# A change to a kernel

A Trainium2 kernel in raw Bass. Each change is traced through the code before it is run; then its result is given, and at the end why.

## The inputs

The reference program's inputs, by name, type and shape:

~~~text
L0_attn_a_resid: float32 [4, 1024, 256]
L0_attn_a_norm_w: float32 [256]
L0_attn_a_skip_w: float32 [512, 256]
L0_attn_a_in_w: float32 [512, 256]
L0_attn_a_conv_w: float32 [512, 4]
L0_attn_a_conv_b: float32 [512]
L0_attn_a_wd1: float32 [128, 512]
L0_attn_a_wd2: float32 [512, 128]
L0_attn_a_wd2_b: float32 [512]
L0_attn_a_wB: float32 [16, 512]
L0_attn_a_wC: float32 [16, 512]
L0_attn_a_A_log: float32 [512, 16]
L0_attn_a_W_D: float32 [512]
L0_attn_a_out_w: float32 [256, 512]
L0_attn_b_Wq: float32 [256, 256]
L0_attn_b_Wk: float32 [256, 256]
L0_attn_b_Wv: float32 [256, 256]
L0_attn_b_Wu: float32 [256, 256]
L0_attn_b_Wo: float32 [256, 256]
L0_ffn_W_q: float32 [256, 128]
L0_ffn_keys: float32 [2, 64, 64]
L0_ffn_down_embed: float32 [512, 256]
L0_ffn_up_embed: float32 [512, 256]
L0_ffn_gate_w: float32 [256, 1024]
L0_ffn_up_w: float32 [256, 1024]
L0_ffn_down_w: float32 [1024, 256]
~~~

## The kernel

This version passes the check below. Parts that the changes do not touch are left out, as marked.

~~~python
from contextlib import ExitStack
import numpy as np
import concourse.bass as bass
from concourse import mybir
FP32 = mybir.dt.float32
FP32R = mybir.dt.float32r
BF16 = mybir.dt.bfloat16
ALU = mybir.AluOpType
ACT = mybir.ActivationFunctionType
AX = mybir.AxisListType
P = 128
BATCH, SEQ, D = 4, 1024, 256
TOKENS = BATCH * SEQ
CHUNK = 512
CHUNKS = TOKENS // CHUNK
TILES = CHUNK // P
KD = D // P
E, N, R, TAPS = 512, 16, 128, 4
KE = E // P
EPS = 1e-5
EXP_LN_SET = "natural_log_exp_and_others"
def need(eng, sem, value):
    if isinstance(value, int) and value <= 0:
        return
    eng.wait_ge(sem, value)
class Chain:
    def __init__(self, eng, sem):
        self.eng, self.sem, self.base, self.k = eng, sem, 0, 0
# ... lines 29 to 35 left out
    def leave(self, times):
        assert self.k == self.steps, f"{self.k} links in the loop's body"
        self.base, self.k = self.outer + times * self.steps, 0
def in_time(ap):
    return ap.rearrange("x (b p h) -> x b h p", b=2, h=2)
PASSES = 2
PE_E = KE // PASSES
# ... lines 43 to 50 stand in the diff
            return ctx.enter_context(nc.sbuf_tensor("m_" + name, shape, dt))
        def sem(name):
            return ctx.enter_context(nc.semaphore("m_" + name))
        def ps(name, shape):
# ... lines 55 to 57 left out
        wd1 = shared.late[:, :].rearrange("p (e r) -> p e r", e=KE)
        wd2 = sb("wd2", [P, E])
        wbc = sb("wbc", [P, KE, P])
        outw = sb("outw", [P, KE, D])
        normw = sb("normw", [P, KD])
        convw = sb("convw", [P, KE, TAPS])
        convb = sb("convb", [P, KE])
        wd2b = sb("wd2b", [P, KE])
        wskip = sb("wskip", [P, KE])
        taps = shared.turned[:, 0:KE * TAPS * P].rearrange("p (e t w) -> p e t w", e=KE, t=TAPS)
# ... lines 68 to 74 stand in the diff
        nothing = sb("nothing", [P, KE, TAPS - 1])
        pause = sb("pause", [P, 2])
        stats = sb("stats", [P, TILES, 6])
# ... lines 78 to 84 left out
        xin = shared.turned[:, KE * TAPS * P:].rearrange("p (e t) -> p e t", e=KE)
# ... lines 86 to 89 left out
        gate = [blocks(shared.even[:, 1, :]), sb("gate", [P, TILES, E])[:, :, :]]
        delta = [blocks(shared.even[:, 2, :]), blocks(shared.high[:, 3, :])]
        dx = [blocks(shared.even[:, 3, :]), blocks(shared.high[:, 2, :])]
# ... lines 93 to 100 stand in the diff
        y = ps("y", [P, TILES, PE_E * P])
        psB, job = ps("psB", [P, CHUNK]), ps("job", [P, 2, CHUNK])
        dA = ps("dA", [P, A_RING, CHUNK])
# ... lines 104 to 109 left out
                                                                       "low_full"))
        off_ready = sem("off_ready")
        w_q, w_ffn, keyz_clear, hi_ready = sem("w_q"), sem("w_ffn"), sem("keyz_clear"), sem("hi_ready")
# ... lines 113 to 119 stand in the diff
        gate_ready, gate_done = sem("gate_ready"), sem("gate_done")
        dve_own, act_own, pool_own = sem("dve_own"), sem("act_own"), sem("pool_own")
        halves = y[:, :, :].rearrange("p (a t) e -> p a (t e)", a=2)
        banks = [job[:, 0, :], job[:, 1, :], halves[:, 0, :], halves[:, 1, :]]
        full = [sem(f"bank{i}_full") for i in range(4)]
        free = [sem(f"bank{i}_free") for i in range(4)]
        HEAD_JOBS = {"turn0": 0, "turn1": 1, "in0": 2, "in1": 3, "in2": 0, "in3": 1, "low": 2, "bc": 3, "dt0": 0,
# ... lines 127 to 163 stand in the diff
        PLACE, taken = {}, [0, 0, 0, 0]
        for k, jobs in enumerate((HEAD_JOBS, NEXT_JOBS)):
# ... lines 166 to 169 left out
        main = [job for M in range(ALL_UNITS) for job in parts_of(PE_AT, M) if job[0][-1] != "+" and job not in PLACE]
        for i, which in enumerate(main + [("out0", CHUNKS - 1), ("out1", CHUNKS - 1)]):
            PLACE[which] = i % 2, taken[i % 2]
            taken[i % 2] += 1
        LAST_BACK = {"back2": psB[:, :], "back3": dA[:, 0, :]}
        def bank(name, k):
            return banks[PLACE[name, k][0]]
        def wait_full(eng, name, k):
            b, i = PLACE[name, k]
            eng.wait_ge(full[b], i + 1)
        def wait_freed(eng, name, k):
            b, i = PLACE[name, k]
            eng.wait_ge(free[b], i + 1)
        def free_of(name, k):
            return free[PLACE[name, k][0]]
        def token_rows(k, i):
            return res[:, :, :].rearrange("p (s h) d -> p s (h d)", h=2)[:, 2 * k + i, :]
# ... lines 187 to 198 stand in the diff
            x_v = dram["x"].rearrange("b (s p h) d -> p (b s) (h d)", p=P, h=2)
            res_v = res[:, :, :].rearrange("p (s h) d -> p s (h d)", h=2)
# ... lines 201 to 210 left out
            for k in range(4):
                sp.dma_start(wbc[:, :, 32 * k:32 * k + N], dram["wB"]).then_inc(w_mid, 16)
                sp.dma_start(wbc[:, :, 32 * k + N:32 * k + 2 * N], dram["wC"]).then_inc(w_mid, 16)
# ... lines 214 to 217 left out
            for M in range(ALL_UNITS):
                c, q, p, n = place(M)
                if M % UNITS == 0:
# ... lines 221 to 238 stand in the diff
                        sp.dma_start(shared.keyz[64 * t:64 * (t + 1), :, t, :], dram["keys"]).then_inc(w_ffn, 16)
                if FETCH <= M < FETCH + PARTS:
                    i, at = (M - FETCH) // KE, slice(CHUNK * ((M - FETCH) % KE), CHUNK * ((M - FETCH) % KE + 1))
                    sp.dma_start(shared.even[:, i, at], dram["ffn_w"][:, i, at]).then_inc(w_ffn, 16)
                need(sp, hc_ready, M - C_RING + 1)
                sp.dma_start(C[:, M % C_RING, :],
                             bc_rows[q, N + n:N + n + 1, :].to_broadcast([P, CHUNK])).then_inc(C_ready[M % C_RING], 16)
        @block.gpsimd
        def _(pool):
# ... lines 248 to 257 left out
            def factors(k):
# ... lines 259 to 268 left out
                pool.tensor_tensor(sc[:, q, 5:7, :], sc[:, q, 2:4, :],
                                   off[:, q, :].unsqueeze(1).to_broadcast([P, 2, TILES]),
                                   ALU.mult).then_inc(factors_ready, 1)
            def times_x(k, e):
                wait_freed(pool, f"dt{e}", k)
                pool.tensor_tensor(dx[k % 2][:, e, :], delta[k % 2][:, e, :], xs[k % 2][:, e, :],
# ... lines 275 to 286 stand in the diff
            pool.memset(pick32[:, :], 0.0)
            own.link(pool.memset(ident[:, :], 0.0))
            own.link(pool.affine_select(out=ident[:, :], in_=ident[:, :], compare_op=ALU.not_equal, fill=1.0,
                                        base=0, pattern=[[-1, P]], channel_multiplier=1))
            for row in (0, 64):
                own.link(pool.affine_select(out=pick32[:, :], in_=pick32[:, :], compare_op=ALU.not_equal, fill=1.0,
                                            base=-row, pattern=[[-1, 2 * N]], channel_multiplier=1))
            pool.memset(pause[:, 1:2], 0.0).then_inc(const_ready, 1)
            factors(0)
# ... lines 296 to 301 left out
            pool.tensor_tensor(skip[:, :, :], ident[:, :].unsqueeze(1).to_broadcast([P, KE, P]),
                               wskip[:, :].unsqueeze(2).to_broadcast([P, KE, P]), ALU.mult).then_inc(taps_ready, 1)
            factors(1)
            pool.wait_ge(dx_ready, PE_E)
            for M in range(ALL_UNITS):
# ... lines 307 to 310 left out
                pool.wait_ge(scan_done, PE_E * (M + 1))
                if q == 0:
                    pool.tensor_copy(carry[:, pair(p), n], u[:, :, CHUNK - 1]).then_inc(carry_ready, 1)
                    pool.wait_ge(carry_ready, UNITS * (c // 2) + N * p + n + 1)
                if M < ALL_UNITS - 1:
                    pool.wait_ge(C_ready[M % C_RING], 16 * (M // C_RING + 1))
# ... lines 317 to 334 left out
        def _(pe):
            def take(name, k):
                b, i = PLACE[name, k]
                need(pe, free[b], i)
                return banks[b]
# ... lines 340 to 345 left out
            def part(name, k):
# ... lines 347 to 357 left out
                elif name == "query":
                    for turned in ("turn0", "turn1"):
                        wait_freed(pe, turned, k)
                    pe.wait_ge(w_q, 16)
                    last = mm(take(name, k), [(shared.wq[:, d, :], rnT[:, d, :]) for d in range(KD)])
                elif name[:2] == "in":
                    e = int(name[2]) * P
                    if e == 0:
                        wait_freed(pe, "turn0", k)
                        wait_freed(pe, "turn1", k)
                    last = mm(take(name, k), [(inw[:, d, e:e + P], rnT[:, d, :]) for d in range(KD)])
# ... lines 369 to 374 stand in the diff
                        pe.wait_ge(taps_ready, e + 1)
                        wait_freed(pe, f"in{e}", k)
                        out = take(name, k)
# ... lines 378 to 380 left out
                elif name in ("low", "bc"):
                    w = wd1 if name == "low" else wbc
                    if not more:
                        pe.wait_ge(xs_ready, KE * (k + 1))
                        out = take(name, k)
# ... lines 386 to 393 left out
                elif name[:2] == "dl":
                    e = int(name[2])
                    pe.wait_ge(ln_ready, KE * k + e + 1)
# ... lines 397 to 399 left out
                elif name == "bl":
                    pe.wait_ge(rows_ready, k + 1)
# ... lines 402 to 404 left out
                elif name[:4] == "back":
                    e = int(name[4])
                    pe.wait_ge(gate_done, PASSES * k + e // PE_E + 1)
# ... lines 408 to 411 left out
                elif name[:3] == "out":
                    i = int(name[3])
                    if not more:
                        if i == 0:
                            wait_freed(pe, "back3", k)
                        out = take(name, k)
                        pe.wait_ge(x_ready, k + 1)
                    h = int(more)
                    nc.tensor.matmul(out[:, h * D:(h + 1) * D], ident[:, :],
                                     token_rows(k, i)[:, h * D:(h + 1) * D], start=True, stop=False)
                    for e in range(KE):
                        last = nc.tensor.matmul(out[:, h * D:(h + 1) * D], in_time(gated[:, e, :])[:, i, h, :],
                                                outw[:, e, :], start=False, stop=e == KE - 1)
                if more or name[:2] not in ("cv", "lo", "bc", "ou"):
                    last.then_inc(full[PLACE[name, k][0]], 1)
            def spread_B(M):
# ... lines 428 to 436 stand in the diff
                    need(pe, gate_done, M // N)
                    for t in range(TILES):
                        for j in range(PE_E):
                            e = PE_E * p + j
                            nc.tensor.matmul(y[:, t, j * P:(j + 1) * P], xs[q][:, e, t * P:(t + 1) * P], skip[:, e, :],
                                             start=t % 2 == 0 and j == 0, stop=False, skip_group_check=True)
                if M < ALL_UNITS - 1:
# ... lines 444 to 451 left out
                last.then_inc(nsum_done, 1)
            def last_out(i, p):
                if p == 0:
                    wait_freed(pe, "back1", CHUNKS - 1)
# ... lines 456 to 483 left out
            spread_B(1)
            part("dt3", 0)
# ... lines 486 to 495 stand in the diff
                        pe.wait_ge(free[b], HEAD_TAKEN[b])
                if M == ALL_UNITS - 1:
                    last_out(0, 0)
                if M >= 2:
                    nsum(M - 2)
            nsum(ALL_UNITS - 2)
# ... lines 502 to 508 stand in the diff
                for t in range(TILES):
                    last = nc.tensor.transpose(out[:, t * P:(t + 1) * P], gate[1][:, t, e * P:(e + 1) * P], ident[:, :])
# ... lines 511 to 515 left out
        def _(act):
# ... lines 517 to 519 left out
            def part(name, k):
                q = k % 2
                if name == "norm":
                    act.wait_ge(factors_ready, k + 1)
                    for j in range(TILES):
                        t = tile_of(k, j)
                        scale = sc[:, q, 3, j:j + 1] if k < CHUNKS else norms.inv[:, t, :]
# ... lines 527 to 529 left out
                elif name == "double":
                    act.wait_ge(factors_ready, k + 1)
                    for j in range(TILES):
                        x = res[:, TILES * k + j, :]
                        last = nc.scalar.activation(x, x, ACT.Identity, bias=sc[:, q, 5, j:j + 1],
                                                    scale=sc[:, q, 4, j:j + 1])
                    last.then_inc(x_ready, 1)
                elif name[:4] == "turn" and k >= CHUNKS:
# ... lines 538 to 540 left out
                    if ASKED[k] == 0:
                        last = nc.scalar.activation(shared.zs[:, 0, d, :], bank(name, k), ACT.Copy)
                    last.then_inc(free_of(name, k), 1)
                elif name == "query":
                    wait_full(act, name, k)
                    nc.scalar.activation(in_time(shared.QT[:, ASKED[k], :]),
                                         bank(name, k).rearrange("x (b h p) -> x b h p", b=2, h=2),
                                         ACT.Copy).then_inc(free_of(name, k), 1)
                elif name[:4] == "high":
                    i = int(name[4])
                    act.wait_ge(w_ffn, 16 * (2 + PARTS))
# ... lines 552 to 558 stand in the diff
                    nc.scalar.activation(shared.weights[0][:, i, :], shared.even[:, i, :],
                                         ACT.Copy).then_inc(hi_ready, 1)
                elif name[:4] == "turn":
                    d = int(name[4])
                    if d == 1:
# ... lines 564 to 568 left out
                        elif k > 1:
                            wait_full(act, "cv3", k - 1)
                        nc.scalar.activation(xin[:, :, 0:TAPS - 1], edge, ACT.Copy)
                    wait_full(act, name, k)
                    nc.scalar.activation(in_time(rnT[:, d, :]),
                                         bank(name, k).rearrange("x (b h p) -> x b h p", b=2, h=2), ACT.Copy,
                                         scale=normw[:, d:d + 1]).then_inc(free_of(name, k), 1)
                elif name[:2] == "in":
                    wait_full(act, name, k)
                    e, ps = int(name[2]), bank(name, k)
                    last = nc.scalar.activation(xin[:, e, TAPS - 1:], ps, ACT.Copy)
                    if k > 0:
                        last.then_inc(free_of(name, k), 1)
                    else:
                        nc.scalar.activation(ps, ps, ACT.Identity, bias=convb[:, e:e + 1],
                                             scale=convw[:, e, TAPS - 1:TAPS]).then_inc(conv_in, 1)
                elif name[:2] == "cv":
                    e = int(name[2])
                    wait_full(act, name, k)
                    nc.scalar.activation(xs[q][:, e, :], bank(name, k), ACT.Identity,
                                         bias=convb[:, e:e + 1]).then_inc(free_of(name, k), 1)
                elif name[:2] == "sk":
                    wait_full(act, name, k)
                    nc.scalar.activation(gate[q][:, int(name[2]), :], bank(name, k),
                                         ACT.Copy).then_inc(free_of(name, k), 1)
                elif name[:2] == "dl":
                    e = int(name[2])
                    act.wait_ge(delta_full, KE * (k - 1) + e + 1)
                    nc.scalar.activation(delta[q][:, e, :], bank(f"dt{e}", k),
                                         ACT.Copy).then_inc(free_of(f"dt{e}", k), 1)
                elif name == "bl":
                    act.wait_ge(low_full, k)
                    nc.scalar.activation(stack[64:, q, :], bank("bc", k)[64:, :],
                                         ACT.Copy).then_inc(free_of("bc", k), 1)
                elif name[:3] == "out":
                    wait_full(act, name, k)
                    nc.scalar.activation(token_rows(k, int(name[3])), bank(name, k),
                                         ACT.Copy).then_inc(free_of(name, k), 1)
                elif name == "sum":
# ... lines 608 to 613 left out
                    for j in range(TILES):
                        last = nc.scalar.activation(scratch(k, j), res[:, tile_of(k, j), :], ACT.Copy,
                                                    accum_out=total[:, q, j:j + 1])
                    own.link(last)
                    nc.scalar.activation(off[:, q, :], total[:, q, :], ACT.Copy, scale=-1.0 / D).then_inc(off_ready, 1)
                elif name == "square":
# ... lines 620 to 622 left out
                                                    bias=off[:, q, j:j + 1], accum_out=squares[:, q, j:j + 1])
                    last.then_inc(stats_ready, 1)
                elif name[:4] == "back":
# ... lines 626 to 631 stand in the diff
                elif name == "bc":
                    wait_full(act, name, k)
                    nc.scalar.activation(stack[:, q, :], bank(name, k), ACT.Copy).then_inc(high_ready, 1)
                    need(act, rows_out, 16 * k)
                    nc.scalar.activation(rows[:, :], bank(name, k)[0:2 * N, :], ACT.Copy).then_inc(rows_ready, 1)
                elif name[:2] == "dt":
                    e, ps = int(name[2]), bank(name, k)
# ... lines 639 to 647 left out
            def silu_x(k):
# ... lines 649 to 651 left out
                nc.scalar.activation(x, x, ACT.Silu).then_inc(xs_ready, KE)
# ... lines 653 to 661 left out
            def decay(s):
                c, q, p, n = place(s // PE_E)
                e = PE_E * p + s % PE_E
# ... lines 665 to 672 stand in the diff
            own.link(nc.scalar.activation(negA[:, :, :], negA[:, :, :], ACT.Copy, scale=-1.0))
            act.wait_ge(const_ready, 1)
            nc.scalar.activation(pick[:, :], pick32[:, :], ACT.Copy)
            nc.scalar.activation(minus[:, :], ident[:, :], ACT.Copy, scale=-1.0)
            nc.scalar.preload_act_table(ACT.Silu)
            part("norm", 0)
            act.wait_ge(w_in, 32)
            act.wait_ge(w_conv, 64)
            part("turn0", 0)
            part("turn1", 0)
# ... lines 683 to 692 left out
            for s in range(A_RING):
                decay(s)
            part("sk0", 0)
            part("sk1", 0)
            decay(A_RING)
            part("sk2", 0)
            part("sk3", 0)
            part("norm", 1)
            for M in range(ALL_UNITS):
# ... lines 702 to 707 stand in the diff
                    part("double", M // 8)
                if M == FIRST_GATE:
                    silu_gate(0)
                    nc.scalar.preload_act_table_set(EXP_LN_SET)
                for name, k in parts_of(ACT_AT, M):
                    if name[:4] == "silu" and (name, k) != ("silu_g", 0):
                        (silu_x if name == "silu_x" else silu_gate)(k)
                        nc.scalar.preload_act_table_set(EXP_LN_SET)
                    elif name[:4] == "silu":
# ... lines 717 to 721 left out
            for i, (name, out) in enumerate(LAST_BACK.items()):
                act.wait_ge(last_full, i + 1)
                nc.scalar.activation(gated[:, int(name[4]), :], out, ACT.Copy).then_inc(last_free, 1)
            nc.scalar.preload_act_table(ACT.Silu)
        @block.vector
        def _(dve):
            own = Chain(dve, dve_own)
            def part(name, k):
# ... lines 730 to 738 left out
                elif name[:2] == "in":
                    e, ps = int(name[2]), bank(name, k)
# ... lines 741 to 745 left out
                    nc.vector.scalar_tensor_tensor(xs[q][:, e, :], xin[:, e, t:t + CHUNK], convw[:, e, t:t + 1], ps,
                                                   ALU.mult, ALU.add).then_inc(free_of(name, k), 1)
                elif name == "bc":
# ... lines 749 to 752 left out
                    dve.wait_ge(rows_ready, k + 1)
                    nc.vector.memset(pause[:, 0:1], 0.0).then_inc(free_of(name, k), 1)
                elif name[:2] == "dt":
                    e = int(name[2])
                    dve.wait_ge(ln_ready, KE * k + e + 1)
                    nc.vector.tensor_tensor(delta[q][:, e, :], bank(name, k), work[:, e % 2, :],
                                            ALU.add).then_inc(free_of(name, k), 1)
                elif name[:4] == "gate":
                    p = int(name[4])
                    dve.wait_ge(nsum_done, UNITS * k + N * (p + 1))
                    dve.wait_ge(gate_ready, k + 1)
                    g = gate[q][:, :, PE_E * P * p:PE_E * P * (p + 1)]
                    nc.vector.tensor_tensor(g, g, y[:, :, :], ALU.mult).then_inc(gate_done, 1)
                elif name[:3] == "out":
# ... lines 767 to 769 left out
                    nc.vector.tensor_tensor(x, x, bank(name, k), ALU.add).then_inc(free_of(name, k), 1)
            def mult(M):
# ... lines 772 to 778 stand in the diff
                                        ALU.mult).then_inc(mult_done, 1)
            def scan(M, j):
# ... lines 781 to 795 stand in the diff
            dve.wait_ge(x_second, 16)
            part("stats", 1)
# ... lines 798 to 801 left out
            for e in range(PE_E):
                part(f"dt{e}", 0)
                wait_freed(dve, f"dt{e}", 0)
                dve.wait_ge(xs_ready, e + 1)
# ... lines 806 to 812 stand in the diff
                if M in (1, 2):
                    part(f"dt{M + 1}", 0)
                for name, k in parts_of(DVE_AT, M):
                    part(name, k)
            M = ALL_UNITS - 1
            dve.wait_ge(C_ready[M % C_RING], 16 * (M // C_RING + 1))
            dve.wait_ge(scan_done, PE_E * ALL_UNITS)
            u = U[:, M % U_RING, :, :]
            nc.vector.tensor_tensor(u, u, C[:, M % C_RING, :].unsqueeze(1).to_broadcast([P, PE_E, CHUNK]),
                                    ALU.mult).then_inc(last_product, 1)
            part("gate1", CHUNKS - 1)
            wait_full(dve, "query", CHUNKS + len(ASKED) - 1)
# ... lines 825 to 836 left out
PIECES = 4
# ... lines 838 to 854 left out
        self.ident = sb("ident", [P, P])
# ... lines 856 to 872 left out
        last = nc.vector.bn_stats(stats[:, j, :], res[:, TILES * c + j, :])
# ... lines 874 to 876 left out
        last = nc.vector.bn_aggr(mv4[:, j, :], stats[:, j, :])
# ... lines 878 to 880 left out
def ffn(nc, res, dram, name, shared, between, norms, first, out=None):
    TURNED = {1: 6, 3: 7} if first else {1: 5, 3: 6, 4: 7}
# ... lines 883 to 895 left out
    with ctx:
        def sb(what, shape, dt=FP32):
            return ctx.enter_context(nc.sbuf_tensor(f"{name}_{what}", shape, dt))
        def sem(what):
            return ctx.enter_context(nc.semaphore(f"{name}_{what}"))
        def ps(what, shape):
            return ctx.enter_context(nc.psum_tensor(f"{name}_{what}", shape, FP32))
        keyz, ident, wq, QT = shared.keyz, shared.ident, shared.wq, shared.QT
# ... lines 904 to 1109 left out
        def _(act):
            pairs = QT[:, :, :].rearrange("x (t s) (u w) -> x t (s u) w", t=2, u=2)
            def prepare(c, asked):
                if asked is not None:
                    act.wait_ge(QT_ready, asked)
                nc.scalar.activation(qs[:, :, :], pairs[:, :, c, :], ACT.Copy).then_inc(qs_ready, 1)
            def high_z(c):
                act.wait_ge(turn_full, c)
                nc.scalar.activation(z[0][:, :, :], psX[:, :, :], ACT.Copy).then_inc(zhi_ready, 1)
            def keep(k, ps):
                nc.scalar.activation(in_time(QT[:, k, :]), ps.rearrange("x (b h p) -> x b h p", b=2, h=2),
                                     ACT.Copy).then_inc(QT_ready, 1)
            def high(c, i):
                act.wait_ge(u_free, KM * c + i + 3)
                nc.scalar.activation(H[0][:, i, :], prod[:, i % 2, :], ACT.Copy).then_inc(hi_ready, 1)
            def chunk(c, more):
                for i in range(KM):
# ... lines 1127 to 1131 left out
                    if i == 0:
                        act.wait_ge(route_full, c + 1)
                        nc.scalar.activation(Rt[:, :, :, :, :].rearrange("p b t h k -> p (b t h k)"), psX[:, 0, :],
                                             ACT.Copy).then_inc(Rt_ready, 1)
                    if i == 2 and turns(c):
                        act.wait_ge(turnq_full, turned_in(c) + 1)
                        nc.scalar.activation(zT, psX[:, :, :], ACT.Copy).then_inc(zT_ready, 1)
                    if i == 3:
                        act.wait_ge(dif_ready, c + 1)
                        nc.scalar.activation(ex[:, :, :], ex[:, :, :], ACT.Exp).then_inc(exp_ready, 1)
# ... lines 1142 to 1147 left out
                    if i == 6 and first and not more:
                        act.wait_ge(ws_whole, 16)
                        whole = shared.turned[:, 2 * KD * 2 * D:2 * KD * 4 * D].rearrange("p (k w) -> p k w", k=KD)
                        nc.scalar.activation(shared.ws[:, 0, :, :], whole, ACT.Copy).then_inc(ws_high, 1)
                high(c, KM - 1)
                if first and not more:
                    for half, ps in enumerate((psX, psG)):
                        act.wait_ge(next_turned, half + 1)
                        nc.scalar.activation(between.z[:, 0, :, half * CHUNK:(half + 1) * CHUNK], ps[:, :, :],
                                             ACT.Copy).then_inc(next_high, 1)
# ... lines 1158 to 1169 left out
        def _(dve):
# ... lines 1171 to 1235 left out
            def product(c, i):
                dve.wait_ge(g_free, KM * c + i + 3)
                dve.wait_ge(u_full, KM * c + i + 1)
                dve.wait_ge(lo_ready, KM * c + i + 1)
                nc.vector.tensor_tensor(prod[:, i % 2, :], psU[:, i % 2, :], sil[:, i % 2, :],
                                        ALU.mult).then_inc(u_free, 1)
# ... lines 1242 to 1325 left out
SEQ_TILES = SEQ // P
Q_SCALE = 0.25
def attention(nc, res, dram, norms, shared, between):
    ctx = ExitStack()
    with ctx:
        def sb(what, shape, dt=FP32):
            return ctx.enter_context(nc.sbuf_tensor("a_" + what, shape, dt))
        def sem(what):
            return ctx.enter_context(nc.semaphore("a_" + what))
        def ps(what, shape):
# ... lines 1336 to 1339 left out
        ident = shared.ident
# ... lines 1341 to 1350 left out
        square = sb("square", [P, SEQ_TILES, D])
# ... lines 1352 to 1541 left out
        def _(act):
            def turned(n, half):
                for k in range(KD):
                    act.wait_ge(turn_full, KD * (HALVES * n + half) + k + 1)
                    nc.scalar.activation(z[0][:, k, half * CHUNK:(half + 1) * CHUNK], (ring, acc)[half][:, k, :],
                                         ACT.Copy).then_inc(z_high, 1)
            def keys_values(first):
                for j in range(SEQ_TILES):
                    act.wait_ge(ring_full, first + j + 1)
                    nc.scalar.activation(kv[:, j, 0:D], ring[:, j % 2, 0:D], ACT.Relu, scale=Q_SCALE)
                    nc.scalar.activation(kv[:, j, D:], ring[:, j % 2, D:], ACT.Copy).then_inc(ring_free, 1)
            def queries(first):
                for half in range(HALVES):
                    for g in range(KD):
                        i = KD * half + g
                        act.wait_ge(ring_full, first + i + 1)
                        nc.scalar.activation(qT[:, g, half * CHUNK:(half + 1) * CHUNK], ring[:, i % 2, :], ACT.Relu,
                                             scale=Q_SCALE).then_inc(ring_free, 1)
            def heads_out(b, half):
                for t in range(TILES * half, TILES * (half + 1)):
                    act.wait_ge(ou_full, SEQ_TILES * b + t + 1)
                    nc.scalar.activation(square[:, t, :], ou[:, t % TILES, 0:D], ACT.Square).then_inc(square_ready, 1)
                    nc.scalar.activation(su[:, t, :], ou[:, t % TILES, D:], ACT.Silu).then_inc(su_ready, 1)
            def back(first):
                for i in range(2):
                    act.wait_ge(ring_full, first + i + 1)
                    nc.scalar.activation(ogT[:, 2 * i:2 * i + 2, :].rearrange("p h d -> p (h d)"), ring[:, i, :],
                                         ACT.Copy).then_inc(ring_free, 1)
# ... lines 1570 to 1582 left out
            nc.scalar.activation(shared.zs[:, 0, :, :], acc[:, :, :], ACT.Copy).then_inc(z_high, 1)
# ... lines 1584 to 1588 left out
            nc.scalar.activation(rinv[:, late, :], rinv[:, late, :], ACT.Exp, scale=-0.5).then_inc(root_ready, 1)
# ... lines 1590 to 1597 left out
        def _(dve):
# ... lines 1599 to 1637 left out
            def scale(b, half):
# ... lines 1639 to 1721 left out
        def sb(name, shape, dt=FP32):
            return ctx.enter_context(nc.sbuf_tensor(name, shape, dt))
# ... lines 1724 to 1772 left out
~~~

## The check

Each version is built for the chip and then run in the instruction-level simulator with its race detector on. The run must end, and the outputs must be finite and agree with the reference within bounds. A version can fail by a data race, a semaphore race, a deadlock, NaN or inf, wrong values, a read of memory that it has not written, or a refusal by the build. The simulator fills memory that was never written with NaN and refuses most reads of bytes that still belong to an earlier tile.

## Change 1, to the kernel above

~~~diff
--- before.py
+++ after.py
@@ -43,8 +43,9 @@
 UNITS = PASSES * N
 ALL_UNITS = CHUNKS * UNITS
 def mamba(nc, res, dram, shared, norms):
-    U_RING, C_RING, A_RING, B_RING = 6, 8, 3, 2
-    ON_POOL, AHEAD = ((3, 7, 10, 14), (4, 9, 14), (3, 7, 11, 14), (3, 6, 10, 14)), 3
+    U_RING, C_RING, A_RING = 6, 3, 3
+    ON_POOL, AHEAD, B_AHEAD = [((3, 7, 10, 14), (4, 9, 14))] + [((3, 7, 14), (6, 9, 12)), ((3, 7, 14), (6, 11))] * 4, 3, 2
+    TURNED, TURN_AHEAD = [((), ())] + [((5, 9, 12), (1, 3, 15))] * (CHUNKS - 1), 2
     ctx = ExitStack()
     with ctx:
         def sb(name, shape, dt=FP32):
@@ -68,7 +69,6 @@
         skip = sb("skip", [P, KE, P])
         negA = sb("negA", [P, KE, N])
         ident = shared.ident
-        pick32 = sb("pick32", [P, 2 * N])
         pick = sb("pick", [P, 2 * N], FP32R)
         minus = sb("minus", [P, P], FP32R)
         mhalf = sb("mhalf", [P, 2, TILES])
@@ -93,8 +93,12 @@
         gated = sb("gated", [P, KE, CHUNK])
         stack = sb("stack", [P, 2, CHUNK], FP32R)
         U = sb("U", [P, U_RING, PE_E, CHUNK])
+        pick32 = U[:, 0, 0, 0:2 * N]
         C = sb("C", [P, C_RING, CHUNK])
-        B = sb("B", [P, B_RING, CHUNK])
+        B = sb("B", [P, CHUNK])
+        dxT = sb("dxT", [P, KE, TILES, P])
+        BT = sb("BT", [P, TILES, N])
+        dAT = sb("dAT", [P, PE_E, CHUNK])
         rows = sb("rows", [2 * N, CHUNK])
         bc_rows = nc.dram_tensor("bc_rows", (2, 2 * N, CHUNK), FP32, kind="Internal").ap()
         carry = sb("carry", [P, KE, N])
@@ -113,7 +117,8 @@
         last_full, last_free, last_product = sem("last_full"), sem("last_free"), sem("last_product")
         high_ready, ln_ready, dx_ready = sem("high_ready"), sem("ln_ready"), sem("dx_ready")
         B_full, rows_ready, rows_out = sem("B_full"), sem("rows_ready"), sem("rows_out")
-        B_ready, pool_mult = [sem(f"B_ready{i}") for i in range(B_RING)], sem("pool_mult")
+        B_ready, pool_mult = sem("B_ready"), sem("pool_mult")
+        UT_ready, UT_turned = sem("UT_ready"), sem("UT_turned")
         C_ready = [sem(f"C_ready{i}") for i in range(C_RING)]
         dA_ready, mult_done, scan_done = sem("dA_ready"), sem("mult_done"), sem("scan_done")
         carry_ready, hc_ready, nsum_done = sem("carry_ready"), sem("hc_ready"), sem("nsum_done")
@@ -127,37 +132,38 @@
                      "dt1": 1, "sk0": 2, "sk1": 3, "dt2": 0, "dt3": 1, "sk2": 2, "sk3": 3}
         NEXT_JOBS = {"turn0": 2, "turn1": 3}
         PE_AT = {0: ("turn0", "turn1"), 1: ("in0",), 2: ("cv0",), 3: ("cv0+",), 4: ("in1", "back2"),
-                 5: ("cv1", "back3"), 6: ("cv1+",), 7: ("in2",), 8: ("cv2",), 9: ("cv2+",), 10: ("in3",),
+                 5: ("cv1", "back3"), 6: ("cv1+", "tr2"), 7: ("in2",), 8: ("cv2",), 9: ("cv2+", "tr3"), 10: ("in3",),
                  11: ("cv3",), 12: ("cv3+",), 13: ("out0",), 14: ("out0+",), 15: ("low",), 16: ("low+",),
                  17: ("bc",), 18: ("bc+",), 19: ("dt0", "bl+"), 20: ("sk0", "dl0+"), 21: ("dt1",),
                  22: ("sk1", "dl1+"), 23: ("dt2",), 24: ("sk2", "dl2+"), 25: ("dt3",), 26: ("sk3", "dl3+"),
-                 27: ("out1",), 28: ("out1+",), 29: ("back0",), 30: ("back1",),
+                 27: ("out1",), 28: ("out1+", "tr0"), 29: ("back0",), 30: ("back1",), 31: ("tr1", "bt"),
                  "late": [(at + d, name, k) for k, at in ((8, 8), (9, 11), (10, 21), (11, 24))
                           for d, name in ((0, "turn0"), (0, "turn1"), (2, "query"))] + [(29, "back1", CHUNKS - 1)]}
         ACT_AT = {0: ("turn0", "turn1"), 1: ("in0",), 2: ("silu_g",), 3: ("cv0",), 4: ("in1", "back2"), 5: ("back3",),
-                  6: ("cv1",), 7: ("in2",), 8: ("sum",), 9: ("cv2",), 10: ("in3",), 11: ("square",), 12: ("cv3",), 13: ("silu_x",),
+                  6: ("cv1", "tr2"), 7: ("in2",), 8: ("sum",), 9: ("cv2", "tr3"), 10: ("in3",), 11: ("square",), 12: ("cv3",), 13: ("silu_x",),
                   15: ("out0",), 16: ("low",), 18: ("bc",), 19: ("bl", "dt0"), 20: ("sk0", "dl0"), 21: ("dt1",),
                   22: ("sk1", "dl1"), 23: ("dt2",), 24: ("sk2", "dl2"), 25: ("dt3",), 26: ("sk3", "dl3"),
-                  27: ("norm",), 28: ("double", "out1"), 29: ("back0",), 30: ("back1",),
+                  27: ("norm",), 28: ("double", "out1", "tr0"), 29: ("back0",), 30: ("back1",), 31: ("tr1", "bt"),
                   "late": [(0, "sum", 8), (1, "square", 8), (2, "sum", 9), (3, "square", 9), (7, "norm", 8),
                            (8, "sum", 10), (9, "turn0", 8), (9, "turn1", 8), (10, "norm", 9), (11, "query", 8),
                            (12, "turn0", 9), (12, "turn1", 9), (14, "query", 9), (16, "square", 10), (18, "sum", 11),
-                           (19, "square", 11), (20, "norm", 10), (21, "high0", 0), (22, "turn0", 10),
+                           (19, "square", 11), (20, "norm", 10), (22, "turn0", 10),
                            (22, "turn1", 10), (23, "norm", 11), (24, "query", 10), (25, "turn0", 11),
-                           (25, "turn1", 11), (26, "high1", 0), (27, "query", 11), (29, "back1", CHUNKS - 1)]}
+                           (25, "turn1", 11), (26, "high0", 0), (27, "query", 11), (28, "high1", 0), (29, "back1", CHUNKS - 1)]}
         FIRST_GATE = 10
         DVE_AT = {2: ("gate1",), 18: ("gate0",), "late": ()}
         POOL_AT = {15: ("factors",), 21: ("dx0",), 23: ("dx1",), 25: ("dx2",), 27: ("dx3",),
                    "late": [(2, "clear", 0), (5, "factors", 8), (7, "factors", 9), (18, "factors", 10),
                             (21, "factors", 11)]}
         BEHIND = {"out0": -1, "out0+": -1, "out1": -1, "out1+": -1, "gate1": -1, "back2": -1, "back3": -1,
-                  "gate0": 0, "back0": 0, "back1": 0, "silu_g": 0, "sum": 2, "square": 2, "factors": 2, "norm": 2, "double": 2}
+                  "gate0": 0, "tr2": 0, "tr3": 0, "back0": 0, "back1": 0, "silu_g": 0, "sum": 2, "square": 2, "factors": 2, "norm": 2, "double": 2}
         ASKED = dict(enumerate((4, 1, 5, 0), CHUNKS))
         def parts_of(at, M):
             c, i = divmod(M, UNITS)
             chunks = [(name, c + BEHIND.get(name, 1)) for name in at.get(i, ())]
             late = [(name, k) for slot, name, k in at["late"] if c == CHUNKS - 1 and slot == i]
-            chunks = [(name, k) for name, k in chunks if 0 <= k < CHUNKS and (name, k) != ("back1", CHUNKS - 1)]
+            chunks = [(name, k) for name, k in chunks if 0 <= k < CHUNKS and (name, k) != ("back1", CHUNKS - 1)
+                      and (k > 0 or name[:2] != "tr")]
             return chunks + late
         def tile_of(k, j):
             return TILES * ASKED.get(k, k) + j
@@ -187,12 +193,16 @@
         def place(M):
             c, i = divmod(M, UNITS)
             return c, c % 2, i // N, i % N
-        pool_units = [M for M in range(ALL_UNITS) if M % N in ON_POOL[M // N % (2 * PASSES)]]
-        BEFORE = [len([m for m in pool_units if m < M]) for M in range(ALL_UNITS)]
+        pool_units = [M for M in range(ALL_UNITS) if M % N in ON_POOL[M // UNITS][M // N % PASSES]]
+        turned_units = [M for M in range(ALL_UNITS) if M % N in TURNED[M // UNITS][M // N % PASSES]]
+        dve_units = [M for M in range(ALL_UNITS) if M not in pool_units and M not in turned_units]
+        def before(units):
+            return [len([m for m in units if m < M]) for M in range(ALL_UNITS + 1)]
+        POOL_BEFORE, TURNED_BEFORE, DVE_BEFORE = before(pool_units), before(turned_units), before(dve_units)
         def pair(p):
             return slice(PE_E * p, PE_E * (p + 1))
         SECOND_LAST = UNITS * (CHUNKS - 1)
-        FETCH, PARTS = SECOND_LAST + C_RING, PIECES * KE
+        FETCH, PARTS = SECOND_LAST + 9, PIECES * KE
         block = ctx.enter_context(nc.Block())
         @block.sync
         def _(sp):
@@ -221,18 +231,18 @@
                     sp.wait_ge(rows_ready, c + 1)
                     sp.dma_start(bc_rows[q, :, :], rows[:, :]).then_inc(rows_out, 16)
                     sp.wait_ge(rows_out, 16 * (c + 1))
-                if M in pool_units:
-                    i = BEFORE[M]
-                    need(sp, pool_mult, i - B_RING + 1)
-                    sp.dma_start(B[:, i % B_RING, :],
-                                 bc_rows[q, n:n + 1, :].to_broadcast([P, CHUNK])).then_inc(B_ready[i % B_RING], 16)
+                if M + B_AHEAD in pool_units:
+                    n_b = place(M + B_AHEAD)[3]
+                    assert n_b >= B_AHEAD
+                    need(sp, pool_mult, POOL_BEFORE[M + B_AHEAD])
+                    sp.dma_start(B[:, :], bc_rows[q, n_b:n_b + 1, :].to_broadcast([P, CHUNK])).then_inc(B_ready, 16)
                 if M == FETCH:
                     for name in ("back2", "back3"):
                         wait_full(sp, name, CHUNKS - 2)
                     sp.wait_ge(nsum_done, SECOND_LAST)
                     sp.wait_ge(dA_ready, PE_E * SECOND_LAST)
-                    sp.wait_ge(mult_done, SECOND_LAST - BEFORE[SECOND_LAST])
-                    sp.wait_ge(pool_mult, BEFORE[SECOND_LAST])
+                    sp.wait_ge(mult_done, DVE_BEFORE[SECOND_LAST])
+                    sp.wait_ge(pool_mult, POOL_BEFORE[SECOND_LAST])
                     sp.wait_ge(keyz_clear, 1)
                     sp.dma_start(shared.wq, dram["W_q"]).then_inc(w_q, 16)
                     for t in range(2):
@@ -275,12 +285,11 @@
                                    ALU.mult).then_inc(dx_ready, 1)
             def mult(M):
                 c, q, p, n = place(M)
-                i = BEFORE[M]
                 pool.wait_ge(dx_ready, KE * c + PE_E * (p + 1))
-                pool.wait_ge(B_ready[i % B_RING], 16 * (i // B_RING + 1))
+                pool.wait_ge(B_ready, 16 * (POOL_BEFORE[M] + 1))
                 need(pool, nsum_done, M - U_RING + 1)
                 pool.tensor_tensor(U[:, M % U_RING, :, :], dx[q][:, pair(p), :],
-                                   B[:, i % B_RING, :].unsqueeze(1).to_broadcast([P, PE_E, CHUNK]),
+                                   B[:, :].unsqueeze(1).to_broadcast([P, PE_E, CHUNK]),
                                    ALU.mult).then_inc(pool_mult, 1)
             pool.memset(mhalf[:, :, :], -0.5)
             pool.memset(nothing[:, :, :], 0.0)
@@ -369,6 +378,19 @@
                 elif name[:2] == "sk":
                     t = int(name[2]) * P
                     last = mm(take(name, k), [(rnT[:, d, t:t + P], skw[:, d, :]) for d in range(KD)])
+                elif name[:2] == "tr":
+                    e = int(name[2])
+                    pe.wait_ge(dx_ready, KE * k + e + 1)
+                    out = take(name, k)
+                    for t in range(TILES):
+                        last = nc.tensor.transpose(out[:, t * P:(t + 1) * P], dx[q][:, e, t * P:(t + 1) * P],
+                                                   ident[:, :])
+                elif name == "bt":
+                    pe.wait_ge(rows_ready, k + 1)
+                    out = take(name, k)
+                    for t in range(TILES):
+                        last = nc.tensor.transpose(out[:, t * 2 * N:(t + 1) * 2 * N], rows[:, t * P:(t + 1) * P],
+                                                   ident[0:2 * N, 0:2 * N])
                 elif name[:2] == "cv":
                     e = int(name[2])
                     if not more:
@@ -428,9 +450,17 @@
                 c, q, p, n = place(M)
                 if M % UNITS == 0:
                     wait_freed(pe, "bc", c)
-                need(pe, mult_done, M - BEFORE[M])
+                need(pe, mult_done, DVE_BEFORE[M])
                 nc.tensor.matmul(psB[:, :], pick[:, n:n + 1].to_broadcast([P, P]), stack[:, q, :], start=True,
                                  stop=True).then_inc(B_full, 1)
+            def turn_product(M, j):
+                s = PE_E * M + j
+                pe.wait_ge(UT_ready, TURNED_BEFORE[M] + 1)
+                pe.wait_ge(scan_done, s - A_RING + 1)
+                for t in range(TILES):
+                    last = nc.tensor.transpose(dA[:, s % A_RING, t * P:(t + 1) * P],
+                                               U[:, M % U_RING, j, t * P:(t + 1) * P], ident[:, :])
+                last.then_inc(UT_turned, 1)
             def nsum(M):
                 c, q, p, n = place(M)
                 if n == 0:
@@ -486,10 +516,14 @@
             part("sk2", 0)
             part("sk3", 0)
             for M in range(ALL_UNITS):
-                if M + 2 < ALL_UNITS and M + 2 not in pool_units:
+                if M + 1 in turned_units:
+                    turn_product(M + 1, 0)
+                if M + 2 in dve_units:
                     spread_B(M + 2)
                 for name, k in parts_of(PE_AT, M):
                     part(name, k)
+                if M + 1 in turned_units:
+                    turn_product(M + 1, 1)
                 if M == 2:
                     pe.wait_ge(taps_ready, KE + 1)
                     for b in (2, 3):
@@ -502,7 +536,7 @@
             nsum(ALL_UNITS - 1)
             last_out(1, 0)
             pe.wait_ge(scan_done, PE_E * ALL_UNITS)
-            pe.wait_ge(mult_done, ALL_UNITS - len(pool_units))
+            pe.wait_ge(mult_done, len(dve_units))
             pe.wait_ge(gate_done, PASSES * CHUNKS)
             for name, out in LAST_BACK.items():
                 e = int(name[4])
@@ -552,7 +586,7 @@
                     if i == 0:
                         act.wait_ge(nsum_done, ALL_UNITS - N + 1)
                     elif i == 2:
-                        act.wait_ge(mult_done, ALL_UNITS - len(pool_units))
+                        act.wait_ge(mult_done, len(dve_units))
                         act.wait_ge(pool_mult, len(pool_units))
                     elif i == 3:
                         act.wait_ge(dA_ready, PE_E * ALL_UNITS)
@@ -626,6 +660,14 @@
                     wait_full(act, name, k)
                     nc.scalar.activation(gated[:, int(name[4]), :], bank(name, k),
                                          ACT.Copy).then_inc(free_of(name, k), 1)
+                elif name[:2] == "tr":
+                    wait_full(act, name, k)
+                    nc.scalar.activation(dxT[:, int(name[2]), :, :].rearrange("p t w -> p (t w)"), bank(name, k),
+                                         ACT.Copy).then_inc(free_of(name, k), 1)
+                elif name == "bt":
+                    wait_full(act, name, k)
+                    ps = bank(name, k)[:, 0:TILES * 2 * N].rearrange("p (t n) -> p t n", t=TILES)
+                    nc.scalar.activation(BT[:, :, :], ps[:, :, 0:N], ACT.Copy).then_inc(free_of(name, k), 1)
                 elif name == "low":
                     wait_full(act, name, k)
                     nc.scalar.activation(rT[:, :], bank(name, k), ACT.Copy).then_inc(free_of(name, k), 1)
@@ -665,8 +707,19 @@
                 if n == 0:
                     wait_freed(act, f"dt{e}", c)
                 need(act, scan_done, s - A_RING + 1)
-                nc.scalar.activation(dA[:, s % A_RING, :], delta[q][:, e, :], ACT.Exp,
+                to = dAT[:, s % PE_E, :] if s // PE_E in turned_units else dA[:, s % A_RING, :]
+                nc.scalar.activation(to, delta[q][:, e, :], ACT.Exp,
                                      scale=negA[:, e, n:n + 1]).then_inc(dA_ready, 1)
+            def product(M):
+                c, q, p, n = place(M)
+                for e in range(PE_E * p, PE_E * (p + 1)):
+                    wait_freed(act, f"tr{e}", c)
+                wait_freed(act, "bt", c)
+                act.wait_ge(nsum_done, M - U_RING + 1)
+                for t in range(TILES):
+                    last = nc.scalar.activation(U[:, M % U_RING, :, t * P:(t + 1) * P], dxT[:, pair(p), t, :], ACT.Copy,
+                                                scale=BT[:, t, n:n + 1])
+                last.then_inc(UT_ready, 1)
             nc.scalar.preload_act_table_set(EXP_LN_SET)
             act.wait_ge(w_A, 16)
             own.link(nc.scalar.activation(negA[:, :, :], negA[:, :, :], ACT.Exp))
@@ -702,6 +755,8 @@
                 if 0 < M < ALL_UNITS - 1:
                     decay(PE_E * (M + 1))
                     decay(PE_E * (M + 1) + 1)
+                if M + TURN_AHEAD in turned_units:
+                    product(M + TURN_AHEAD)
                 if M in (0, 1):
                     part(f"dt{M + 2}", 0)
                 if M in (5, 8):
@@ -772,7 +827,7 @@
                 c, q, p, n = place(M)
                 if n == 0:
                     dve.wait_ge(dx_ready, KE * c + PE_E * (p + 1))
-                dve.wait_ge(B_full, M - BEFORE[M] + 1)
+                dve.wait_ge(B_full, DVE_BEFORE[M] + 1)
                 need(dve, nsum_done, M - U_RING + 1)
                 nc.vector.tensor_tensor(U[:, M % U_RING, :, :], dx[q][:, pair(p), :],
                                         psB[:, :].unsqueeze(1).to_broadcast([P, PE_E, CHUNK]),
@@ -781,15 +836,19 @@
                 c, q, p, n = place(M)
                 s, e = PE_E * M + j, PE_E * p + j
                 u = U[:, M % U_RING, j, :]
+                decay, product = dA[:, s % A_RING, :], u
+                if M in turned_units:
+                    dve.wait_ge(UT_turned, PE_E * TURNED_BEFORE[M] + j + 1)
+                    decay, product = dAT[:, j, :], dA[:, s % A_RING, :]
                 if j == 0:
                     if M in pool_units:
-                        dve.wait_ge(pool_mult, BEFORE[M] + 1)
-                    else:
-                        dve.wait_ge(mult_done, M - BEFORE[M] + 1)
+                        dve.wait_ge(pool_mult, POOL_BEFORE[M] + 1)
+                    elif M in dve_units:
+                        dve.wait_ge(mult_done, DVE_BEFORE[M] + 1)
                     if q == 1 and n == 0:
                         dve.wait_ge(carry_ready, UNITS * (c // 2) + N * (p + 1))
                 dve.wait_ge(dA_ready, s + 1)
-                nc.vector.tensor_tensor_scan(u, dA[:, s % A_RING, :], u, carry[:, e, n:n + 1] if q else 0.0,
+                nc.vector.tensor_tensor_scan(u, decay, product, carry[:, e, n:n + 1] if q else 0.0,
                                              ALU.mult, ALU.add).then_inc(scan_done, 1)
             dve.wait_ge(x_first, 16)
             part("stats", 0)
@@ -806,7 +865,7 @@
                 nc.vector.tensor_tensor(dx[0][:, e, :], delta[0][:, e, :], xs[0][:, e, :], ALU.mult).then_inc(dx_ready, 1)
             mult(0)
             for M in range(ALL_UNITS):
-                if M + 1 < ALL_UNITS and M + 1 not in pool_units:
+                if M + 1 in dve_units:
                     mult(M + 1)
                 for j in range(PE_E):
                     scan(M, j)
~~~

### Trace

1. Hunks in order.
- Ring constants: C_RING 8→3, B ring removed, ON_POOL indexed per chunk, new TURNED and TURN_AHEAD.
- `pick32` becomes a view of `U[:, 0, 0, 0:2 * N]`. New buffers are `dxT`, `BT` and `dAT`.
- Semaphores: one `B_ready`, plus `UT_ready` and `UT_turned`.
- Schedules: jobs tr0..tr3 and bt are added to PE_AT and ACT_AT. high0/high1 move to 26/28. BEHIND and the filter in `parts_of` change.
- Counters: POOL_BEFORE, TURNED_BEFORE, DVE_BEFORE. FETCH is now +9.
- SP: B is fetched two units ahead. Pool `mult` uses the single B.
- PE: tr, bt and `turn_product`, plus a guard on `spread_B`.
- ACT: tr, bt, the `decay` target and `product`.
- DVE: `mult` and `scan` operands and counts.

2. Space, per partition. C gives back 5·2048 = 10240 bytes, B gives back 2048 and pick32 128, which is 12416. Added: dxT 4·4·128·4 = 8192, BT 256, dAT 4096, which is 12544. Growth is 128 bytes. The total cannot be formed and the growth is small. Semaphores fall in number (C_ready −5, B_ready −1, UT +2).

3. Does pick32 inside U slot 0 get overwritten before ACT copies it? Pool fills it, then `const_ready`, then ACT copies it into `pick`. The first U writer is DVE `mult(0)`, which needs `B_full` ≥ 1. `spread_B(0)` reads `stack`, written by ACT after the `pick` copy in queue order. The U write therefore follows the copy.

4. Single B. At slot M, SP fetches for unit M+2 after `need(sp, pool_mult, POOL_BEFORE[M + B_AHEAD])`, so every earlier pool multiply has finished and also consumed its B_ready. Only one DMA is in flight on B_ready, and full multiples of 16 are unambiguous. The smallest pool n is 3, so n_b ≥ 2 holds and q is the same chunk's. First trip: M=1 fetches unit 3, waiting for 0. Middle trip: M=33 fetches unit 35, n=3, of chunk 1, after slot 32's `rows_out` wait. C with three slots: slot M needs hc_ready ≥ M−2, which a pool that has finished the units up to M−3 supplies. Pool's exact loop head is left out, but at AHEAD=3 unit M+3's B is issued at SP slot M+1, which needs nothing later than that.

5. Turned units, chunk 1, M=37 (n=5). ACT at iteration 35 runs `product(37)`: it waits for tr0, tr1 and bt to be freed and nsum_done ≥ 32, so U slot 37%6=1's last reader, nsum(31), is done. The scale `BT[:, t, n:n + 1]` is [P,1], legal on ScalarE, and partitions are tokens in both operands. PE at iteration 36 transposes U[1] j=0 into dA slot 74%3=2 after scan_done ≥ 72, so scan 71, the slot's last reader, is done. j=1 goes to slot 0 after scan_done ≥ 73. DVE's scan waits for UT_turned and dA_ready, takes decay from dAT[j] and product from dA, and writes U only after PE has read it. `decay(s)` for s=74 writes dAT[0], its first use; in a later turned unit the last user was at least four steps earlier and is covered by scan_done ≥ s−2. The next decay into dA slot 2, s=77, needs scan 74. The counts agree.

6. Is BT or dxT overwritten too early? Unit n=15 of pass 1 is slot 31, so its `product` runs at ACT iteration 29, before bt at 31. tr0 at 28 follows the pass 0 products (slot 10 at the latest). `rows` is overwritten by ACT's next bc, after ACT's own `wait_full` for bt, so PE's reads are over. Reads of fresh dxT and BT come after `wait_freed(act, ...)`, a completion wait on the same engine's write. The PE branch uses `q`; its definition would be in left-out lines.

7. Banks. PLACE alternates 0/1 over `main`, in the order of PE_AT. `take` waits `need(pe, free[b], i)`, so a job needs the job two places earlier in `main` to be freed. In a middle chunk slots 4..10 give in1(a), back2(b), cv1(a), back3(b), tr2(a), in2(b), cv2(a), tr3(b), in3(a). tr2 needs cv1 freed; ACT slot 6 lists cv1 before tr2. tr3 needs in2 freed, ACT slot 7. At slots 27..31 the order is out1, tr0, back0, back1, tr1, bt. tr0 needs sk3 (ACT 26), back0 needs out1 (ACT 28, listed before tr0), back1 needs tr0, tr1 needs back0, bt needs back1. All of these run forward in ACT's order.

8. Does the last chunk keep this property? There c=7. Jobs with BEHIND 1 have k=8 and are dropped, but tr2 and tr3 have BEHIND 0, so k=7 stays. PE's late list adds `turn0`, `turn1` for k=8 at slot 8 and its query at slot 10. The PE bank jobs of that stretch are:
- slot 4 back2, bank x;
- slot 5 back3, bank y;
- slot 6 tr2(7), bank x;
- slot 8 turn0(8), bank y, then turn1(8), bank x;
- slot 9 tr3(7), bank y.
So tr3(7) directly follows turn0(8) in bank y, and its `take` waits until turn0(8) has been freed.

9. Who frees turn0(8)? ACT, in the branch `elif name[:4] == "turn" and k >= CHUNKS:`, ending in `last.then_inc(free_of(name, k), 1)`. ACT's late list holds `(9, "turn0", 8), (9, "turn1", 8)`. `parts_of` ends with `return chunks + late`, so at M = 7·32+9 = 233 ACT's list is tr3(7), turn0(8), turn1(8); cv2(8) is dropped. ACT first runs tr3(7), whose first line is `wait_full(act, name, k)`.

10. Can that wait be met? The full increment comes from PE's last transpose of tr3(7), behind `take`, which needs turn0(8) freed. That increment sits behind ACT's blocked wait. PE: tr3(7) waits for free of turn0(8). ACT: turn0(8) waits behind full of tr3(7). Could another increment satisfy the free count? Each job adds one to its bank's free, and i counts all earlier users including turn0(8). Later users of bank y are behind PE's stalled stream. The count stays one short. The new entry had no counterpart before: ACT's slot 9 held only cv2, dropped in chunk 7.

11. Is it avoidable by timing? Each engine issues its waits in program order, so no schedule breaks the cycle. ACT's elided lines 717 to 721 handle the silu cases and evidently call `part`; the printed loop walks the list in order.

12. FETCH+9 at slot 233: even blocks hold chunk 6's q=0 data. tr2/tr3 of k=6 finished in chunk 6, so no new reader appears there. high0/high1 moved later only; their waits use `len(dve_units)`, 512 minus the other lists in total.

13. Weighing. Steps 2 to 7 leave no fault for chunks 0 to 6. The cycle of steps 8 to 10 is certain in chunk 7, between PE's `take("tr3", 7)` and ACT's `wait_full` for the same job. The forecast is a deadlock near unit 233.

Verdict before the run: it deadlocks (chance of passing: 4 in 100).

### Result

The version deadlocked.

~~~text
DeadlockException: Deadlock detected!
simulate(): machine quiescent with 36 timeline(s) still parked — deadlock:
  core 0 I-11188: parked on SemWait { wait: SyncWait { sync_type: semaphore, id: 139, ant_name: Some("m_dA_ready"), wait_mode: sem_ge_imm, wait_value: Some(471), wait_reg: None }, receive_overhead_ns: 7 }
  core 0 I-2037: parked on SemWait { wait: SyncWait { sync_type: semaphore, id: 141, ant_name: Some("m_scan_done"), wait_mode: sem_ge_imm, wait_value: Some(472), wait_reg: None }, receive_overhead_ns: 8 }
  core 0 I-6403: parked on SemWait { wait: SyncWait { sync_type: semaphore, id: 154, ant_name: Some("m_bank0_free"), wait_mode: sem_ge_imm, wait_value: Some(111), wait_reg: None }, receive_overhead_ns: 29 }
[cut]
~~~

## Trying a fix

Steps 8 to 10 found it. `m_bank0_free` at 111 is PE's `take` for `tr3` of chunk 7, whose predecessor `turn0` of 8 ACT frees only after it. DVE's `m_dA_ready` 471 and Pool's `m_scan_done` 472 follow. ACT must copy both turns before `tr3`; the message is cut.

~~~diff
--- before.py
+++ after.py
@@ -146,5 +146,5 @@
                   27: ("norm",), 28: ("double", "out1", "tr0"), 29: ("back0",), 30: ("back1",), 31: ("tr1", "bt"),
                   "late": [(0, "sum", 8), (1, "square", 8), (2, "sum", 9), (3, "square", 9), (7, "norm", 8),
-                           (8, "sum", 10), (9, "turn0", 8), (9, "turn1", 8), (10, "norm", 9), (11, "query", 8),
+                           (8, "sum", 10), (8, "turn0", 8), (8, "turn1", 8), (10, "norm", 9), (11, "query", 8),
                            (12, "turn0", 9), (12, "turn1", 9), (14, "query", 9), (16, "square", 10), (18, "sum", 11),
                            (19, "square", 11), (20, "norm", 10), (22, "turn0", 10),
~~~

ACT now frees `turn0` and `turn1` of 8 at slot 8, where PE fills them, and reaches `tr3` at slot 9. PE's slot 8 needs `norm` of 8 from ACT's slot 7 and scans whose decays are already issued. Bank counts and space stay the same, and the later bank jobs of chunk 7 run forward in ACT's order. The risk is a hidden fault after unit 233 or in a left-out line, which seems smaller than the evidence for a pass. Chance of passing: 84 in 100.

The patched version passed the check.

The pass confirms that taking turn0 of 8 before `tr3` ends the stall; the patched version was not run on a chip. The patch cures the fault and keeps the change, only taking both turns a slot earlier. "ACT must copy both turns before `tr3`" is false: only turn0 shares bank 0 with it, while turn1 of 8 is in bank 1. Putting ACT's `tr3` after turn0 would also do.

## Why change 1 failed

The rule comes from the code: a bank job starts once its bank's previous job is freed, and ACT runs its list in order. Before the change, ACT's slot 9 held only `cv2`, which chunk 7 drops, so no new job stood before the late turns. A chip would likely hang too: the Trainium skill's TensorE page gives ScalarE a strict FIFO, and on TensorE only LDWEIGHTS is pulled ahead.

The trace in hindsight. The forecast of a deadlock near unit 233 was right, and steps 8 to 10 decided it.

Step 12 is false in "512 minus the other lists in total": `ALL_UNITS` is 8 · 32 = 256. The same step's "FETCH+9 at slot 233" should read FETCH = 224 + 9 = 233. Its "their waits use `len(dve_units)`" is also false of high0 and high1: that wait stands under `elif i == 2:`, and high0 waits for `nsum_done` under `if i == 0:`. None of these touches the cycle.

Step 11 guessed at left-out lines with "evidently call `part`"; the deadlock bears that out. Step 4 left Pool's loop head open, and step 6 left the definition of `q` open. The patched version keeps both parts, and the check finds no fault there.

To carry over. When a job is added to two engines' slot tables that share a ring of banks, work out each bank's order in the chunk with special late jobs, and check that the freeing engine's list, late entries appended last, takes each bank's jobs in that same order. That is needed but not enough: its list must also wait for no job, in any bank, that the filling engine reaches only after a `take` whose free stands later in the list.
